# A change to a kernel

A Trainium2 kernel in raw Bass. Each change is traced through the code before it is run; then its result is given, and at the end why.

## The inputs

The reference program's inputs, by name, type and shape:

~~~text
x: float32 [8, 256, 160]
ctx_2048: float32 [8, 512, 256]
fside_S_0: float32 [256]
L0_xattn_Wq: float32 [160, 160]
L0_xattn_Wk: float32 [256, 160]
L0_xattn_Wv: float32 [256, 160]
L0_xattn_Wk_ip: float32 [256, 160]
L0_xattn_Wv_ip: float32 [256, 160]
L0_xattn_Wout: float32 [160, 160]
L0_xattn_bout: float32 [160]
L1_xattn_Wq: float32 [160, 160]
L1_xattn_Wk: float32 [160, 256]
L1_xattn_Wv: float32 [160, 256]
L1_xattn_Wk_ip: float32 [160, 256]
L1_xattn_Wv_ip: float32 [160, 256]
L1_xattn_Wo: float32 [160, 160]
L1_xattn_bo: float32 [160]
~~~

## The kernel

This version passes the check below. Parts that the changes do not touch are left out, as marked.

~~~python
from contextlib import ExitStack
import concourse.bass as bass
from concourse import mybir
F32 = mybir.dt.float32
BF16 = mybir.dt.bfloat16
ACT = mybir.ActivationFunctionType
ALU = mybir.AluOpType
AX = mybir.AxisListType.X
B, S, C, CD, L, T = 8, 256, 160, 256, 512, 77
H = 20
D = C // H
SCALE = float(D) ** -0.5
SEM_SCALE = 0.5
P = 128
LAYERS = 2
ITEMS = LAYERS * B
HG = 4
NG = H // HG
QT = S // P
KC = L // P
PARTS = 3
STACK = PARTS * PARTS * D
MROW = 96
MR = 2 * PARTS
KROWS = MROW + MR
RING = 10
FUSED = 4
VW = 32
IPC = 9
class Signal:
    def __init__(self, sem, per, unit=1):
        self.sem, self.per, self.unit = sem, per, unit
    def start(self, eng):
        eng.sem_inc(self.sem, self.per * self.unit)
# ... lines 35 to 45 stand in the diff
        def sb(name, shape, dt=F32):
            return ctx.enter_context(nc.sbuf_tensor(name, shape, dt))
        def sem(name):
            return ctx.enter_context(nc.semaphore(name))
        wkt = sb("wkt", [P, 2, 3 * P])
        wki = sb("wki", [P, 2, 3 * P])
        wvt = sb("wvt", [P, 2, LAYERS * C])
        wvi = sb("wvi", [P, 2, LAYERS * C])
        wq_sb = sb("wq_sb", [P, LAYERS, 2, 2 * P])
        wo_sb = sb("wo_sb", [P, LAYERS, NG, C])
# ... lines 56 to 64 stand in the diff
        qt32 = sb("qt32", [P, 2, S])
        gram = sb("gram", [T, L])
        e_txt = sb("e_txt", [P, QT, T])
# ... lines 68 to 70 left out
        ks = sb("ks", [P, NG, HG, L], BF16)
        qs = sb("qs", [P, NG, HG, S], BF16)
        vals = sb("vals", [P, LAYERS, B, KC + 1, C])
        vtile = sb("vtile", [P, NG, KC, HG, VW])
        probs = sb("probs", [P, RING, KC * S])
        sem_q = sb("sem_q", [P, QT, L - T])
        sem_k = sb("sem_k", [P, PARTS, KC * S], BF16)
        fused = sb("fused", [P, FUSED, L - T], BF16)
        mx = sb("mx", [P, NG, QT, 2, HG])
        mres = sb("mres", [P, QT, 2, HG])
# ... lines 81 to 87 stand in the diff
        q_parts = sb("q_parts", [P, PARTS, 2 * S], BF16)
        q_rest = sb("q_rest", [P, 2 * S])
        UNITS = ["k0", "krem", "q", "k1", "s0", "s1"]
# ... lines 91 to 95 left out
        bank = [ctx.enter_context(nc.psum_tensor(f"bank{i}", [P, 512], F32)) for i in range(2)]
        sc = [ctx.enter_context(nc.psum_tensor(f"by_key{i}", [P, 2, 512], F32)) for i in range(2)]
        pv_bank = ctx.enter_context(nc.psum_tensor("pv_bank", [P, 512], F32))
# ... lines 99 to 105 stand in the diff
        waited_pool = sem("waited_pool")
        waited_dve = sem("waited_dve")
# ... lines 108 to 119 stand in the diff
        m_split = Signal(sem("m_split"), 4 * NG)
        m_turned = Signal(sem("m_turned"), NG)
        m_row_out = Signal(sem("m_row_out"), NG)
        m_row_in = Signal(sem("m_row_in"), HG * NG, 16)
        s_ready = Signal(sem("s_ready"), H)
        probs_ready = Signal(sem("probs_ready"), H)
        v_placed = Signal(sem("v_placed"), NG)
        pv_ready = Signal(sem("pv_ready"), NG)
# ... lines 128 to 137 stand in the diff
        y_stored = Signal(sem("y_stored"), 2, 16)
        q1_mm = Signal(sem("q1_mm"), 1)
        q1_hi = Signal(sem("q1_hi"), 1)
# ... lines 141 to 159 stand in the diff
        block = ctx.enter_context(nc.Block())
        def passes(item):
            def run(eng):
                for layer in range(LAYERS):
                    n0 = layer * B
                    item(n0, layer)
                    with eng.Fori(n0 + 1, n0 + B - 1) as n:
                        item(n, layer)
                    item(n0 + B - 1, layer)
# ... lines 169 to 209 stand in the diff
                        if load_next:
                            sp.wait_ge(products.sem, products.at(b, pe_job["v4"]))
                            load_batch(b + 1)
                        sp.wait_ge(dve_prep.sem, dve_prep.at(b, dve_job["semq1"]))
                        sp.dma_start(sem_q_dram[b], sem_q[:, :, :]).then_inc(sem_q_stored.sem, 16)
                    sp.wait_ge(split_done.sem, split_done.at(b, 2 * u + 2))
                    done = unit_stored[u].sem
                    src = parts[u]
# ... lines 218 to 223 stand in the diff
                            dst = k_stack[int(name[1]), b, r, :, 0:P, :]
                            sp.dma_start(dst.rearrange("i c k -> c i k"), src).then_inc(done, 16)
                        elif name == "krem":
                            for layer in range(LAYERS):
                                dst = k_stack[layer, b, r, :, P:C, :]
                                sp.dma_start(dst.rearrange("i c k -> c i k"),
                                             src[layer * CT:(layer + 1) * CT]).then_inc(done, 16)
                        else:
                            dst = q_stack[0, b, :, r, 0:P, :]
# ... lines 233 to 243 stand in the diff
                sp.dma_start(ks[0:STACK, g, :, :], k_stack[layer, b].rearrange(
                    "j i (d h) k -> (j i d) h k", d=D)[:, HG * g:HG * g + HG, :]).then_inc(kq_in[g].sem, 16)
# ... lines 246 to 258 left out
            def item(n, layer):
                b = n - layer * B
                edge = isinstance(n, int)
                last_of_layer = edge and b == B - 1
                nxt = None if edge and n == ITEMS - 1 else ((1, 0) if last_of_layer else (layer, b + 1))
                for g in range(NG):
# ... lines 265 to 270 stand in the diff
                            sp.wait_ge(q1_stored.sem, q1_stored.at(nxt[1], 6))
                        load_kq(*nxt, g - 1)
# ... lines 273 to 298 left out
            def store_y(n, layer):
                sp.wait_ge(y_ready.sem, y_ready.at(n, 2))
                dst = (x1_dram if layer == 0 else out)[n - layer * B]
# ... lines 302 to 305 left out
            sp.wait_ge(y_stored.sem, y_stored.at(ITEMS - 1, 2))
        @block.gpsimd
# ... lines 308 to 317 stand in the diff
                    pool.wait_ge(unit_stored[u].sem, unit_stored[u].at(b, 0))
                    pool.sem_inc(waited_pool, 1)
                    pool.tensor_copy(parts[u][:, 1, :], rest[u]).then_inc(split_done.sem, 1)
# ... lines 321 to 331 left out
            def split_max(n, g):
# ... lines 333 to 344 left out
                pool.wait_ge(m_split.sem, m_split.at(n, at + 2))
                pool.sem_inc(waited_pool, 1)
# ... lines 347 to 362 stand in the diff
            for g in range(NG - 1):
                place_values(0, 0, 0, g)
            split_max(0, 0)
            def item(n, layer):
                b = n - layer * B
                edge = isinstance(n, int)
                last_of_layer = edge and b == B - 1
                nxt = None if edge and n == ITEMS - 1 else ((1, 0) if last_of_layer else (layer, b + 1))
                for g in range(NG):
# ... lines 372 to 379 left out
                    if g >= 2 and nxt is not None:
                        pool.wait_ge(pv_ready.sem, pv_ready.at(n, g - 1))
                        place_values(n + 1, *nxt, g - 2)
                    if g == NG - 1 and nxt is not None:
# ... lines 384 to 392 stand in the diff
                        pool.sem_inc(waited_pool, 1)
                        pool.tensor_copy(q_parts[:, 1, :], q_rest[:, :]).then_inc(q1_split.sem, 1)
                        pool.wait_ge(q1_split.sem, q1_split.at(n - 1, 1))
# ... lines 396 to 407 stand in the diff
                        "v2": ("d", "s1_r", 0), "txt": ("d", "k0_r", 1), "v3": ("d", "krem_r", 1),
                        "v4": ("d", "q_r", 1), "pT": ("d", "k1_r", 1), "semq0": ("a", "gram", 1),
                        "semq1": ("a", "v0", 1), "s0": ("a", "v1", 1), "s1": ("a", "v2", 1)}[name]
                sig, jobs = (act_prep, act_job) if last[0] == "a" else (dve_prep, dve_job)
                pe.wait_ge(sig.sem, sig.at(b, jobs[last[1]] - (0 if last[2] else sig.per)))
            def done(mm):
                mm.then_inc(products.sem, 1)
            with pe.Fori(0, B) as b:
                def keys(name, cols):
                    o = pbank[(pe_job[name] - 1) % 8]
                    free_bank(b, name)
                    for w, ks_ in ((wkt, slice(0, T)), (wki, slice(T, L))):
                        for a in range(2):
                            mm = pe.matmul(o[:, ks_], w[:, a, cols], ctx_sb[:, a, ks_],
                                           start=(a == 0), stop=(a == 1))
                    done(mm)
                def values(i):
                    name = f"v{i}"
                    o = pbank[(pe_job[name] - 1) % 8][:, 0:LAYERS * C]
                    free_bank(b, name)
                    w = wvt if i == 0 else wvi
                    c = max(i - 1, 0)
                    for a in range(2):
                        mm = pe.matmul(o, ctx_sb[:, a, c * P:(c + 1) * P], w[:, a, :],
                                       start=(a == 0), stop=(a == 1))
                    done(mm)
                pe.wait_ge(ctx_in.sem, ctx_in.at(b, 2))
# ... lines 435 to 440 stand in the diff
                    pe.matmul(o[:, m, :], wq_sb[:, 0, 0, m * P:(m + 1) * P], x_sb[:, 0, :], start=True, stop=False)
                    mm = pe.matmul(o[:, m, :], wq_sb[0:CT, 0, 1, m * P:(m + 1) * P], x_sb[0:CT, 1, :],
# ... lines 443 to 467 left out
                pe.wait_ge(act_prep.sem, act_prep.at(b, act_job["pT"]))
# ... lines 469 to 472 left out
                for h in range(2):
                    free_bank(b, f"s{h}")
                    for c in range(2):
                        k = 2 * h + c
                        mm = pe.matmul(pbank[6 + h][:, c * S:(c + 1) * S], gram[:, k * P:(k + 1) * P],
                                       pT_txt[:, :], start=True, stop=True)
                    done(mm)
# ... lines 480 to 541 stand in the diff
                for m in range(2):
                    o = misc[:, m * S:(m + 1) * S]
                    pe.matmul(o, wq_sb[:, 1, 0, m * P:(m + 1) * P], y_sb[:, 0, :], start=True, stop=False)
                    mm = pe.matmul(o, wq_sb[0:CT, 1, 1, m * P:(m + 1) * P], y_sb[0:CT, 1, :],
# ... lines 546 to 577 stand in the diff
                        if g == 2 and q1_here(n, layer):
                            pe.wait_ge(q1_rest.sem, q1_rest.at(n - 1, 1))
# ... lines 580 to 599 stand in the diff
                    mm = pe.matmul(misc[0:c1 - c0, m * S:(m + 1) * S], wo_sb[:, 1, g, c0:c1],
                                   hs[:, g, :], start=(g == 0), stop=(g == NG - 1))
            mm.then_inc(y_mm.sem, 1)
        @block.scalar
# ... lines 604 to 610 stand in the diff
                    return pbank[(pe_job[name] - 1) % 8]
                def copy(name, dst, src, **kw):
                    return act.activation(dst, src, kw.pop("func", ACT.Copy), **kw).then_inc(act_prep.sem, 1)
# ... lines 614 to 616 left out
                def values(i):
                    act.wait_ge(products.sem, products.at(b, pe_job[f"v{i}"]))
                    keep = {"scale": rows_sb[:, i:i + 1]} if i < 2 else {}
                    copy("v", vals[:, :, bass.ds(b, 1), i, :].rearrange("p l a c -> p (l a) c"),
                         bank_of(f"v{i}")[:, 0:LAYERS * C].rearrange("p (l c) -> p l c", l=LAYERS), **keep)
# ... lines 622 to 632 left out
                act.wait_ge(products.sem, products.at(b, pe_job["gram"]))
# ... lines 634 to 640 left out
                for i in range(3, 5):
                    values(i)
                act.wait_ge(products.sem, products.at(b, pe_job["pT"]))
# ... lines 644 to 659 stand in the diff
                act.activation(mrow[:, :], misc[0:MR * HG, :].bitcast(BF16)[:, 0:S], ACT.Copy)\
                    .then_inc(m_row_out.sem, 1)
            def copy_pv(n, g):
                act.wait_ge(pv_ready.sem, pv_ready.at(n, g + 1))
                act.wait_ge(hs_ready.sem, hs_ready.at(n, g))
                act.activation(pv_sb[:, :], pv_bank[:, 0:S], ACT.Copy).then_inc(pv_copied.sem, 1)
            take_m_rows(0, 0)
# ... lines 667 to 674 stand in the diff
                        copy_pv(n - 1, NG - 1)
                    if g < NG - 1:
# ... lines 677 to 684 stand in the diff
                        act.activation(q_parts[:, 0, :], misc[:, :], ACT.Copy).then_inc(q1_hi.sem, 1)
            passes(item)(act)
            copy_pv(ITEMS - 1, NG - 1)
        @block.vector
# ... lines 689 to 695 stand in the diff
                def take_rest(u):
                    name = UNITS[u]
                    dve.wait_ge(act_prep.sem, act_prep.at(b, act_job[name + "_hi"]))
# ... lines 699 to 708 left out
                dve.wait_ge(act_prep.sem, act_prep.at(b, act_job["e1"]))
# ... lines 710 to 714 left out
                dve.wait_ge(sem_q_stored.sem, sem_q_stored.at(b, 0))
                for t in range(QT):
                    dve.wait_ge(products.sem, products.at(b, pe_job[f"semq{t}"]))
# ... lines 718 to 743 stand in the diff
                dve.wait_ge(y_stored.sem, y_stored.at(n, 0))
                for m, rows in enumerate((P, CT)):
                    dve.scalar_tensor_tensor(out=y_sb[0:rows, m, :], in0=misc[0:rows, m * S:(m + 1) * S],
# ... lines 747 to 769 stand in the diff
                        dve.wait_ge(q1_hi.sem, q1_hi.at(n - 1, 1))
                        dve.wait_ge(q1_split.sem, q1_split.at(n - 1, 0))
                        dve.tensor_tensor(q_rest[:, :], misc[:, :], q_parts[:, 0, :], ALU.subtract)\
# ... lines 773 to 778 stand in the diff
           L1_xattn_Wv_ip, L1_xattn_Wo, L1_xattn_bo):
    import numpy as np
# ... lines 781 to 798 left out
    kind = np.zeros((MR, L), f)
    kind[:PARTS, :T] = -1
    kind[PARTS:, T:] = -1
    ones = np.zeros((P, KC, VW), f)
# ... lines 803 to 819 stand in the diff
        "wv_ip": np.concatenate([np.asarray(L0_xattn_Wv_ip), np.asarray(L1_xattn_Wv_ip).T], axis=1),
        "wq": wq,
        "wo": np.stack([by_value_rows(L0_xattn_Wout), by_value_rows(np.asarray(L1_xattn_Wo).T)]),
        "bo": np.stack([np.asarray(L0_xattn_bout), np.asarray(L1_xattn_bo)]),
# ... lines 824 to 830 stand in the diff
    nc = bacc.Bacc("TRN2", target_bir_lowering=False, num_devices=1)
    args = [nc.dram_tensor(k, v.shape, mybir.dt.from_np(v.dtype), kind="ExternalInput").ap()
# ... lines 833 to 837 left out
~~~

## The check

Each version is built for the chip and then run in the instruction-level simulator with its race detector on. The run must end, and the outputs must be finite and agree with the reference within bounds. A version can fail by a data race, a semaphore race, a deadlock, NaN or inf, wrong values, a read of memory that it has not written, or a refusal by the build. The simulator fills memory that was never written with NaN and refuses most reads of bytes that still belong to an earlier tile.

## Change 1, to the kernel above

~~~diff
--- before.py
+++ after.py
@@ -35,11 +35,12 @@
     def at(self, turn, count):
         return turn * (self.per * self.unit) + (self.per + count) * self.unit
 def build(nc, xT, ctxT, mask, wk_text, wk_ip, wv_text, wv_ip, wq, wo, bo,
-          ident, key_kind, value_ones, den_of, first_rows, out):
+          ident, key_kind, value_ones, den_pick, first_rows, out):
     k_stack = nc.dram_tensor("k_stack", (LAYERS, B, PARTS, PARTS, D * H, L), BF16, kind="Internal").ap()
     q_stack = nc.dram_tensor("q_stack", (LAYERS, B, PARTS, PARTS, D * H, S), BF16, kind="Internal").ap()
     sem_q_dram = nc.dram_tensor("sem_q_dram", (B, P, QT, L - T), F32, kind="Internal").ap()
     sem_k_dram = nc.dram_tensor("sem_k_dram", (B, P, PARTS, KC * S), BF16, kind="Internal").ap()
+    sem_k32_dram = nc.dram_tensor("sem_k32_dram", (B, P, KC * S), F32, kind="Internal").ap()
     x1_dram = nc.dram_tensor("x1_dram", (B, C, S), F32, kind="Internal").ap()
     CT = C - P
     with ExitStack() as ctx:
@@ -56,9 +57,9 @@
         bo_sb = sb("bo_sb", [P, LAYERS, 2])
         id_f = sb("id_f", [P, P])
         id_b = sb("id_b", [P, P], BF16)
-        den_sb = sb("den_sb", [P, P])
+        pick_sb = sb("pick_sb", [P, 2 * HG])
         rows_sb = sb("rows_sb", [P, 2])
-        mask_sb = sb("mask_sb", [P, S])
+        mask_sb = sb("mask_sb", [P, LAYERS, QT])
         ctx_sb = sb("ctx_sb", [P, 2, L])
         x_sb = sb("x_sb", [P, 2, S])
         kt32 = sb("kt32", [P, 2, T])
@@ -81,7 +82,9 @@
         mpart = sb("mpart", [P, QT, 2, PARTS, HG], BF16)
         mrow = sb("mrow", [MR * HG, S], BF16)
         pv_sb = sb("pv_sb", [P, S])
-        inv = sb("inv", [P, S])
+        inv = sb("inv", [P, QT, HG, 2])
+        inv_wide = sb("inv_wide", [P, QT, HG, VW])
+        sem_k32 = sb("sem_k32", [P, KC * S])
         hs = sb("hs", [P, NG, S])
         res = sb("res", [P, 2, S])
         y_sb = sb("y_sb", [P, 2, S])
@@ -99,7 +102,8 @@
         misc = ctx.enter_context(nc.psum_tensor("misc", [P, 512], F32))
         pbank = [sc[0][:, 0, :], sc[0][:, 1, :], sc[1][:, 0, :], sc[1][:, 1, :],
                  bank[0][:, :], bank[1][:, :], pv_bank[:, :], misc[:, :]]
-        consts_in = sem("consts_in")
+        keys_in = sem("keys_in")
+        weights_in = sem("weights_in")
         init_done = sem("init_done")
         kinds_in = sem("kinds_in")
         id_b_ready = sem("id_b_ready")
@@ -108,12 +112,13 @@
         ctx_in = Signal(sem("ctx_in"), 2, 16)
         x_in = Signal(sem("x_in"), 2, 16)
         products = Signal(sem("products"), 16)
-        act_prep = Signal(sem("act_prep"), 18)
+        act_prep = Signal(sem("act_prep"), 20)
         dve_prep = Signal(sem("dve_prep"), 13)
         split_done = Signal(sem("split_done"), 12)
         unit_stored = [Signal(sem(f"stored_{u}"), k, 16) for u, k in zip(UNITS, (3, 6, 6, 3, 1, 1))]
         sem_q_stored = Signal(sem("sem_q_stored"), 1, 16)
-        prep_signals = [ctx_in, x_in, products, act_prep, dve_prep, split_done, sem_q_stored, *unit_stored]
+        sem_k32_stored = Signal(sem("sem_k32_stored"), 1, 16)
+        prep_signals = [ctx_in, x_in, products, act_prep, dve_prep, split_done, sem_q_stored, sem_k32_stored, *unit_stored]
         kq_in = [Signal(sem(f"kq_in{g}"), 2, 16) for g in range(NG)]
         a_ready = Signal(sem("a_ready"), 2 * H)
         a_taken = Signal(sem("a_taken"), 2 * H)
@@ -128,10 +133,12 @@
         pv_copied = Signal(sem("pv_copied"), NG)
         den_ready = Signal(sem("den_ready"), NG)
         inv_ready = Signal(sem("inv_ready"), NG)
-        hs_unmasked = Signal(sem("hs_unmasked"), NG)
+        inv_widened = Signal(sem("inv_widened"), NG)
+        scale_ready = Signal(sem("scale_ready"), NG)
+        s_added = Signal(sem("s_added"), 2 * NG)
         hs_ready = Signal(sem("hs_ready"), NG)
         sem_q_in = Signal(sem("sem_q_in"), 1, 16)
-        sem_k_in = Signal(sem("sem_k_in"), 1, 16)
+        sem_k_in = Signal(sem("sem_k_in"), 2, 16)
         res_in = Signal(sem("res_in"), 2, 16)
         y_mm = Signal(sem("y_mm"), 1)
         y_ready = Signal(sem("y_ready"), 2)
@@ -141,19 +148,19 @@
         q1_rest = Signal(sem("q1_rest"), 1)
         q1_split = Signal(sem("q1_split"), 2)
         q1_stored = Signal(sem("q1_stored"), 6, 16)
-        pe_signals = [a_ready, m_turned, s_ready, pv_ready, den_ready, y_mm, q1_mm, products]
+        pe_signals = [a_ready, m_turned, s_ready, pv_ready, den_ready, scale_ready, y_mm, q1_mm, products]
         act_signals = [act_prep, m_row_out, probs_ready, pv_copied, q1_hi]
-        dve_signals = [dve_prep, a_taken, inv_ready, y_ready, q1_rest]
-        pool_signals = [split_done, m_split, v_placed, hs_unmasked, hs_ready, q1_split]
-        dma_signals = [ctx_in, x_in, *unit_stored, sem_q_stored, *kq_in, m_row_in, sem_q_in, sem_k_in,
+        dve_signals = [dve_prep, a_taken, s_added, inv_ready, hs_ready, y_ready, q1_rest]
+        pool_signals = [split_done, m_split, v_placed, inv_widened, q1_split]
+        dma_signals = [ctx_in, x_in, *unit_stored, sem_q_stored, sem_k32_stored, *kq_in, m_row_in, sem_q_in, sem_k_in,
                        res_in, y_stored, q1_stored]
-        N_CONST = 7 + 5 * LAYERS + HG
+        N_WEIGHTS = 6 + 5 * LAYERS
         pe_job = {n: i + 1 for i, n in enumerate(
             ["k0", "krem", "q", "k1", "gram", "v0", "v1", "v2",
              "txt", "v3", "v4", "pT", "semq0", "semq1", "s0", "s1"])}
         act_job = {n: i + 1 for i, n in enumerate(
             ["k0_32", "k0_hi", "krem_32", "krem_hi", "q_32", "q_hi", "k1_hi", "gram", "v0", "v1", "v2",
-             "e0", "e1", "v3", "v4", "pT", "s0_hi", "s1_hi"])}
+             "e0", "e1", "v3", "v4", "pT", "s0_32", "s0_hi", "s1_32", "s1_hi"])}
         dve_job = {n: i + 1 for i, n in enumerate(
             ["k0_r", "krem_r", "q_r", "k1_r", "max", "nmax", "rsum", "p0", "p1", "semq0", "semq1",
              "s0_r", "s1_r"])}
@@ -169,41 +176,37 @@
             return run
         def q1_here(n, layer):
             return (layer == 0 and not (isinstance(n, int) and n == 0)) or (isinstance(n, int) and n == B)
+        def made(layer, j):
+            return (2, 1, 4, 3)[j] if layer == 0 else j + 1
         def y_here(n):
             return not (isinstance(n, int) and n == 0)
         @block.sync
         def _(sp):
             for s in dma_signals:
                 s.start(sp)
-            def const(dst, src):
-                sp.dma_start(dst, src).then_inc(consts_in, 16)
-            const(wkt[:, :, :], wk_text.rearrange("(a p) c -> p a c", p=P))
-            const(wki[:, :, :], wk_ip.rearrange("(a p) c -> p a c", p=P))
+            def load_batch(b):
+                sp.dma_start(ctx_sb[:, 0, :], ctxT[b, 0:P, :]).then_inc(ctx_in.sem, 16)
+                sp.dma_start(ctx_sb[:, 1, :], ctxT[b, P:CD, :]).then_inc(ctx_in.sem, 16)
+                sp.dma_start(x_sb[:, 0, :], xT[b, 0:P, :]).then_inc(x_in.sem, 16)
+                sp.dma_start(x_sb[0:CT, 1, :], xT[b, P:C, :]).then_inc(x_in.sem, 16)
+            def const(dst, src, arrived=weights_in):
+                sp.dma_start(dst, src).then_inc(arrived, 16)
+            const(wkt[:, :, :], wk_text.rearrange("(a p) c -> p a c", p=P), keys_in)
+            const(wki[:, :, :], wk_ip.rearrange("(a p) c -> p a c", p=P), keys_in)
+            load_batch(0)
             for layer in range(LAYERS):
                 const(wq_sb[:, layer, 0, :], wq[layer, 0:P, :])
                 const(wq_sb[0:CT, layer, 1, :], wq[layer, P:C, :])
             const(wvt[:, :, :], wv_text.rearrange("(a p) c -> p a c", p=P))
             const(wvi[:, :, :], wv_ip.rearrange("(a p) c -> p a c", p=P))
             const(id_f[:, :], ident)
-            const(den_sb[:, :], den_of)
             const(rows_sb[:, :], first_rows)
+            const(pick_sb[:, :], den_pick)
             for layer in range(LAYERS):
                 const(wo_sb[:, layer, :, :], wo[layer])
                 const(bo_sb[:, layer, 0:1], bo[layer, 0:P].rearrange("(p a) -> p a", a=1))
                 const(bo_sb[0:CT, layer, 1:2], bo[layer, P:C].rearrange("(p a) -> p a", a=1))
-            sp.wait_ge(init_done, 4)
-            for j in range(HG):
-                const(mask_sb[VW * j + IPC:VW * j + IPC + D, :],
-                      mask.rearrange("(a s) -> a s", a=1).broadcast_to((D, S)))
-            for g in range(NG):
-                for j in range(HG):
-                    sp.dma_start(ks[MROW:KROWS, g, j, :], key_kind).then_inc(kinds_in, 16)
-                    sp.dma_start(vtile[:, g, :, j, :], value_ones).then_inc(kinds_in, 16)
-            def load_batch(b):
-                sp.dma_start(ctx_sb[:, 0, :], ctxT[b, 0:P, :]).then_inc(ctx_in.sem, 16)
-                sp.dma_start(ctx_sb[:, 1, :], ctxT[b, P:CD, :]).then_inc(ctx_in.sem, 16)
-                sp.dma_start(x_sb[:, 0, :], xT[b, 0:P, :]).then_inc(x_in.sem, 16)
-                sp.dma_start(x_sb[0:CT, 1, :], xT[b, P:C, :]).then_inc(x_in.sem, 16)
+            const(mask_sb[:, 0, :], mask)
             def store_batch(b, load_next):
                 for u, name in enumerate(UNITS):
                     if name == "s0":
@@ -218,6 +221,8 @@
                     if name in ("s0", "s1"):
                         h = int(name[1])
                         sp.dma_start(sem_k_dram[b, :, :, h * L:(h + 1) * L], src).then_inc(done, 16)
+                        if name == "s1":
+                            sp.dma_start(sem_k32_dram[b], sem_k32[:, :]).then_inc(sem_k32_stored.sem, 16)
                         continue
                     for r in range(PARTS):
                         if name in ("k0", "k1"):
@@ -233,11 +238,15 @@
                             sp.dma_start(dst.rearrange("j c k -> c j k"), src[:, :, 0:S]).then_inc(done, 16)
                             dst = q_stack[0, b, :, r, P:C, :]
                             sp.dma_start(dst.rearrange("j c k -> c j k"), src[0:CT, :, S:2 * S]).then_inc(done, 16)
-            load_batch(0)
             with sp.Fori(0, B - 1) as b:
                 store_batch(b, True)
             store_batch(B - 1, False)
-            for s in (*unit_stored, sem_q_stored):
+            sp.wait_ge(init_done, 5)
+            for g in range(NG):
+                for j in range(HG):
+                    sp.dma_start(ks[MROW:KROWS, g, j, :], key_kind).then_inc(kinds_in, 16)
+                    sp.dma_start(vtile[:, g, :, j, :], value_ones).then_inc(kinds_in, 16)
+            for s in (*unit_stored, sem_q_stored, sem_k32_stored):
                 sp.wait_ge(s.sem, s.at(B - 1, s.per))
             sp.wait_ge(kinds_in, 2 * H * 16)
             def load_kq(layer, b, g):
@@ -265,6 +274,8 @@
                     if g == 0 and layer == 0:
                         sp.wait_ge(s_ready.sem, s_ready.at(n, 0))
                         sp.dma_start(sem_k[:, :, :], sem_k_dram[b]).then_inc(sem_k_in.sem, 16)
+                        sp.wait_ge(s_added.sem, s_added.at(n, 0))
+                        sp.dma_start(sem_k32[:, :], sem_k32_dram[b]).then_inc(sem_k_in.sem, 16)
                     if g >= 1 and nxt is not None:
                         sp.wait_ge(s_ready.sem, s_ready.at(n, HG * g))
                         if g == 1 and nxt[0] == 1:
@@ -308,10 +319,11 @@
         def _(pool):
             for s in pool_signals:
                 s.start(pool)
-            pool.memset(mask_sb[:, :], 1.0).then_inc(init_done, 1)
+            pool.memset(mask_sb[:, 1, :], 1.0).then_inc(init_done, 1)
+            pool.memset(gram[:, 0:T], 0.0).then_inc(init_done, 1)
             pool.memset(ks[:, :, :, :], 0.0).then_inc(init_done, 1)
             pool.memset(qs[:, :, :, :], 0.0).then_inc(init_done, 1)
-            pool.memset(gram[:, 0:T], 0.0).then_inc(init_done, 1)
+            pool.memset(inv_wide[:, :, :, :], 0.0).then_inc(init_done, 1)
             with pool.Fori(0, B) as b:
                 for u, name in enumerate(UNITS):
                     pool.wait_ge(dve_prep.sem, dve_prep.at(b, dve_job[name + "_r"]))
@@ -347,16 +359,16 @@
                 pool.tensor_copy(part(1), r1).then_inc(s, 1)
                 pool.wait_ge(m_split.sem, m_split.at(n, at + 3))
                 pool.tensor_tensor(part(2), r1, part(1), ALU.subtract).then_inc(s, 1)
-            def normalise(n, layer, g):
+            def widen(n, layer, g):
                 pool.wait_ge(inv_ready.sem, inv_ready.at(n, g + 1))
-                pool.wait_ge(y_mm.sem, y_mm.at(n, 0))
-                pool.tensor_tensor(hs[:, g, :], pv_sb[:, :], inv[:, :], ALU.mult)\
-                    .then_inc((hs_unmasked if layer == 0 else hs_ready).sem, 1)
-                if layer == 0:
-                    pool.wait_ge(hs_unmasked.sem, hs_unmasked.at(n, g + 1))
-                    pool.wait_ge(consts_in, N_CONST * 16)
-                    pool.tensor_tensor(hs[:, g, :], hs[:, g, :], mask_sb[:, :], ALU.mult)\
-                        .then_inc(hs_ready.sem, 1)
+                pool.wait_ge(scale_ready.sem, scale_ready.at(n, g))
+                pool.sem_inc(waited_pool, 1)
+                shape = (P, QT, HG, IPC)
+                pool.tensor_copy(inv_wide[:, :, :, 0:IPC], inv[:, :, :, 0:1].broadcast_to(shape))
+                pool.tensor_tensor(inv_wide[:, :, :, IPC:2 * IPC], inv[:, :, :, 1:2].broadcast_to(shape),
+                                   mask_sb[:, layer, :].rearrange("p (t a b) -> p t a b", a=1, b=1)
+                                   .broadcast_to(shape), ALU.mult).then_inc(inv_widened.sem, 1)
+            pool.wait_ge(weights_in, N_WEIGHTS * 16)
             for s in (act_prep,):
                 pool.wait_ge(s.sem, s.at(B - 1, act_job["s1_hi"]))
             pool.wait_ge(kinds_in, 2 * H * 16)
@@ -384,9 +396,9 @@
                         pool.wait_ge(pv_ready.sem, pv_ready.at(n, NG - 1))
                         place_values(n + 1, *nxt, NG - 2)
                     if g > 0:
-                        normalise(n, layer, g - 1)
+                        widen(n, layer, g - 1)
                     elif not (edge and n == 0):
-                        normalise(n - 1, 0 if edge and n == B else layer, NG - 1)
+                        widen(n - 1, 0 if edge and n == B else layer, NG - 1)
                     if g == 1 and q1_here(n, layer):
                         pool.wait_ge(q1_rest.sem, q1_rest.at(n - 1, 1))
                         pool.wait_ge(q1_stored.sem, q1_stored.at(n - 1, 0))
@@ -396,12 +408,12 @@
                         pool.tensor_tensor(q_parts[:, 2, :], q_rest[:, :], q_parts[:, 1, :],
                                            ALU.subtract).then_inc(q1_split.sem, 1)
             passes(item)(pool)
-            normalise(ITEMS - 1, 1, NG - 1)
+            widen(ITEMS - 1, 1, NG - 1)
         @block.tensor
         def _(pe):
             for s in pe_signals:
                 s.start(pe)
-            pe.wait_ge(consts_in, N_CONST * 16)
+            pe.wait_ge(keys_in, 2 * 16)
             def free_bank(b, name):
                 last = {"k0": ("a", "e1", 0), "krem": ("a", "v3", 0), "q": ("a", "v4", 0), "k1": ("a", "pT", 0),
                         "gram": ("d", "semq0", 0), "v0": ("d", "semq1", 0), "v1": ("d", "s0_r", 0),
@@ -435,6 +447,7 @@
                 keys("k0", slice(0, P))
                 keys("krem", slice(2 * P, 3 * P))
                 free_bank(b, "q")
+                pe.wait_ge(weights_in, N_WEIGHTS * 16)
                 pe.wait_ge(x_in.sem, x_in.at(b, 2))
                 o = pbank[2].rearrange("p (a s) -> p a s", a=2)
                 for m in range(2):
@@ -480,62 +493,78 @@
             pe.wait_ge(dve_prep.sem, dve_prep.at(B - 1, dve_prep.per))
             pe.wait_ge(act_prep.sem, act_prep.at(B - 1, act_prep.per))
             pe.wait_ge(id_b_ready, 1)
-            def by_query(n, g, j):
-                if j == 0:
+            def by_query(n, g, i):
+                if i == 0:
                     pe.wait_ge(kq_in[g].sem, kq_in[g].at(n, 2))
-                for t in range(QT):
-                    i = 2 * HG * g + 2 * j + t
-                    pe.wait_ge(a_taken.sem, a_taken.at(n, i - 1))
-                    pe.matmul(bank[t][:, :], qs[0:MROW, g, j, t * P:(t + 1) * P], ks[0:MROW, g, j, :],
-                              start=True, stop=True).then_inc(a_ready.sem, 1)
+                j, t = divmod(i, QT)
+                pe.wait_ge(a_taken.sem, a_taken.at(n, 2 * HG * g + i - 1))
+                pe.matmul(bank[t][:, :], qs[0:MROW, g, j, t * P:(t + 1) * P], ks[0:MROW, g, j, :],
+                          start=True, stop=True).then_inc(a_ready.sem, 1)
             def by_key(n, layer, g, j):
                 h = HG * g + j
                 o = sc[j % 2]
-                if j == 0:
+                here = layer == 0 and j % 2 == 0
+                if made(layer, j) == 1:
                     pe.wait_ge(m_row_in.sem, m_row_in.at(n, HG * (g + 1)))
-                    if g == 0 and layer == 0:
-                        pe.wait_ge(sem_k_in.sem, sem_k_in.at(n, 1))
-                pe.wait_ge(probs_ready.sem, probs_ready.at(n, h - 1))
+                if g == 0 and here and j == 0:
+                    pe.wait_ge(sem_k_in.sem, sem_k_in.at(n, 2))
+                if layer == 0 and j % 2:
+                    pe.wait_ge(s_added.sem, s_added.at(n, 2 * g + j // 2))
+                else:
+                    pe.wait_ge(probs_ready.sem, probs_ready.at(n, h - 1))
                 for half_ in range(2):
                     for c in range(2):
                         k = 2 * half_ + c
                         mm = pe.matmul(o[:, half_, c * S:(c + 1) * S], ks[0:KROWS, g, j, k * P:(k + 1) * P],
-                                       qs[0:KROWS, g, j, :], start=(layer == 1 or c == 0), stop=(layer == 1),
-                                       skip_group_check=(layer == 0))
-                    if layer == 0:
+                                       qs[0:KROWS, g, j, :], start=(not here or c == 0), stop=not here,
+                                       skip_group_check=here)
+                    if here:
                         for i in range(PARTS):
                             mm = pe.matmul(o[:, half_, :], id_b[:, :], sem_k[:, i, half_ * L:(half_ + 1) * L],
                                            start=False, stop=(i == PARTS - 1), skip_group_check=True)
                 mm.then_inc(s_ready.sem, 1)
-            def times_values(n, g):
-                pe.wait_ge(probs_ready.sem, probs_ready.at(n, HG * (g + 1)))
-                pe.wait_ge(inv_ready.sem, inv_ready.at(n, g))
-                pe.wait_ge(v_placed.sem, v_placed.at(n, g + 1))
-                for c in range(KC):
+            def times_values(n, g, chunks):
+                if 0 in chunks:
+                    pe.wait_ge(probs_ready.sem, probs_ready.at(n, HG * (g + 1)))
+                    pe.wait_ge(hs_ready.sem, hs_ready.at(n, g))
+                    pe.wait_ge(v_placed.sem, v_placed.at(n, g + 1))
+                for c in chunks:
                     for j in range(HG):
                         mm = pe.matmul(pv_bank[VW * j:VW * (j + 1), 0:S], vtile[:, g, c, j, :],
                                        probs[:, (HG * g + j) % RING, c * S:(c + 1) * S],
                                        start=(c == 0), stop=(c == KC - 1))
-                mm.then_inc(pv_ready.sem, 1)
+                if KC - 1 in chunks:
+                    mm.then_inc(pv_ready.sem, 1)
             def denominators(n, g):
                 pe.wait_ge(pv_copied.sem, pv_copied.at(n, g + 1))
-                pe.matmul(pv_bank[:, S:2 * S], den_sb[:, :], pv_sb[:, :], start=True, stop=True)\
-                    .then_inc(den_ready.sem, 1)
-            def turn_max(n, g, after=None):
+                for t in range(QT):
+                    mm = pe.matmul(pv_bank[:, S + t * 2 * HG:S + (t + 1) * 2 * HG], pv_sb[:, t * P:(t + 1) * P],
+                                   pick_sb[:, :], start=True, stop=True)
+                mm.then_inc(den_ready.sem, 1)
+            def turn_inverses(n, g):
+                pe.wait_ge(inv_widened.sem, inv_widened.at(n, g + 1))
+                for t in range(QT):
+                    mm = pe.transpose(pv_bank[:, S + t * P:S + (t + 1) * P],
+                                      inv_wide[:, t, :, :].rearrange("p h r -> p (h r)"), id_f[:, :])
+                mm.then_inc(scale_ready.sem, 1)
+            def turn_max(n, g):
                 pe.wait_ge(m_split.sem, m_split.at(n, 4 * (g + 1)))
                 pe.wait_ge(m_row_out.sem, m_row_out.at(n, g))
                 for t in range(QT):
                     mm = pe.transpose(misc[0:MR * HG, :].bitcast(BF16)[:, t * P:(t + 1) * P],
                                       mpart[:, t, :, :, :].rearrange("p a b c -> p (a b c)"), id_b[:, :])
                 mm.then_inc(m_turned.sem, 1)
-            def project_out(n, layer):
-                pe.wait_ge(hs_ready.sem, hs_ready.at(n, NG))
-                pe.wait_ge(m_row_out.sem, m_row_out.at(n + 1, 2))
-                for m, (c0, c1) in enumerate(((0, P), (P, C))):
-                    for g in range(NG):
-                        mm = pe.matmul(misc[0:c1 - c0, m * S:(m + 1) * S], wo_sb[:, layer, g, c0:c1],
-                                       hs[:, g, :], start=(g == 0), stop=(g == NG - 1))
-                mm.then_inc(y_mm.sem, 1)
+            def project_out(n, layer, steps):
+                if 0 in steps:
+                    pe.wait_ge(hs_ready.sem, hs_ready.at(n, NG))
+                    pe.wait_ge(m_row_out.sem, m_row_out.at(n + 1, 2))
+                for step in steps:
+                    m, g = divmod(step, NG)
+                    c0, c1 = ((0, P), (P, C))[m]
+                    mm = pe.matmul(misc[0:c1 - c0, m * S:(m + 1) * S], wo_sb[:, layer, g, c0:c1],
+                                   hs[:, g, :], start=(g == 0), stop=(g == NG - 1))
+                if 2 * NG - 1 in steps:
+                    mm.then_inc(y_mm.sem, 1)
             def project_q1(n):
                 pe.wait_ge(y_ready.sem, y_ready.at(n, 2))
                 pe.wait_ge(m_row_out.sem, m_row_out.at(n + 1, 3))
@@ -546,32 +575,39 @@
                                    start=False, stop=True)
                 mm.then_inc(q1_mm.sem, 1)
             for g in range(2):
-                for j in range(HG):
-                    by_query(0, g, j)
+                for i in range(QT * HG):
+                    by_query(0, g, i)
             turn_max(0, 0)
             def item(n, layer):
-                b = n - layer * B
                 edge = isinstance(n, int)
                 final = edge and n == ITEMS - 1
+                heads = (1, 0, 3, 2) if layer == 0 else (0, 1, 2, 3)
                 for g in range(NG):
                     ahead = (n, g + 2) if g + 2 < NG else (None if final else (n + 1, g + 2 - NG))
                     before = (n, g - 1) if g > 0 else (None if edge and n == 0 else (n - 1, NG - 1))
-                    def a(j):
+                    def a(i):
                         if ahead is not None:
-                            by_query(*ahead, j)
+                            by_query(*ahead, i)
+                    def values(*chunks):
+                        if before:
+                            times_values(*before, chunks)
                     if g == 0:
                         a(0)
+                        values(0, 1)
                         a(1)
-                        if before:
-                            times_values(*before)
-                        by_key(n, layer, g, 0)
-                        by_key(n, layer, g, 1)
+                        values(2, 3)
+                        by_key(n, layer, g, heads[0])
+                        a(2)
+                        by_key(n, layer, g, heads[1])
                     else:
-                        by_key(n, layer, g, 0)
+                        by_key(n, layer, g, heads[0])
                         a(0)
-                        by_key(n, layer, g, 1)
+                        by_key(n, layer, g, heads[1])
                         a(1)
-                        times_values(*before)
+                        values(0, 1)
+                        a(2)
+                        values(2, 3)
+                    a(3)
                     if g < NG - 1:
                         if g == 1 and y_here(n):
                             pe.wait_ge(y_ready.sem, y_ready.at(n - 1, 2))
@@ -580,20 +616,29 @@
                         turn_max(n, g + 1)
                     elif not final:
                         turn_max(n + 1, 0)
-                    by_key(n, layer, g, 2)
-                    a(2)
+                    by_key(n, layer, g, heads[2])
+                    a(4)
                     if before:
                         denominators(*before)
-                    by_key(n, layer, g, 3)
-                    a(3)
+                    by_key(n, layer, g, heads[3])
+                    a(5)
+                    if before:
+                        turn_inverses(*before)
+                    a(6)
                     if g == 0 and y_here(n):
-                        project_out(n - 1, 0 if edge and n == B else layer)
+                        out_layer = 0 if edge and n == B else layer
+                        project_out(n - 1, out_layer, range(0, NG))
+                        a(7)
+                        project_out(n - 1, out_layer, range(NG, 2 * NG))
+                    else:
+                        a(7)
                     if g == 1 and q1_here(n, layer):
                         project_q1(n - 1)
             passes(item)(pe)
             n = ITEMS - 1
-            times_values(n, NG - 1)
+            times_values(n, NG - 1, range(KC))
             denominators(n, NG - 1)
+            turn_inverses(n, NG - 1)
             pe.wait_ge(hs_ready.sem, hs_ready.at(n, NG))
             for m, (c0, c1) in enumerate(((0, P), (P, C))):
                 for g in range(NG):
@@ -604,7 +649,7 @@
         def _(act):
             for s in act_signals:
                 s.start(act)
-            act.wait_ge(consts_in, N_CONST * 16)
+            act.wait_ge(weights_in, N_WEIGHTS * 16)
             act.activation(id_b[:, :], id_f[:, :], ACT.Copy).then_inc(id_b_ready, 1)
             with act.Fori(0, B) as b:
                 def bank_of(name):
@@ -644,16 +689,22 @@
                 copy("pT", pT_txt[:, :], bank_of("pT")[0:T, 0:S])
                 for h in range(2):
                     act.wait_ge(products.sem, products.at(b, pe_job[f"s{h}"]))
+                    act.wait_ge(sem_k32_stored.sem, sem_k32_stored.at(b, 0))
+                    copy("s32", sem_k32[:, h * L:(h + 1) * L], bank_of(f"s{h}"))
                     high_part(4 + h)
             for s in unit_stored:
                 act.wait_ge(s.sem, s.at(B - 1, s.per))
             act.wait_ge(split_done.sem, split_done.at(B - 1, split_done.per))
-            def exponentials(n, g, j):
+            def exponentials(n, layer, g, j):
                 h = HG * g + j
-                act.wait_ge(s_ready.sem, s_ready.at(n, h + 1))
-                act.wait_ge(pv_ready.sem, pv_ready.at(n, (h - RING) // HG + 1))
-                act.activation(probs[:, h % RING, :], sc[j % 2][:, :, :].rearrange("p a b -> p (a b)"),
-                               ACT.Exp, scale=SCALE).then_inc(probs_ready.sem, 1)
+                if layer == 0 and j % 2:
+                    act.wait_ge(s_added.sem, s_added.at(n, 2 * g + j // 2 + 1))
+                    src = probs[:, h % RING, :]
+                else:
+                    act.wait_ge(s_ready.sem, s_ready.at(n, HG * g + made(layer, j)))
+                    act.wait_ge(pv_ready.sem, pv_ready.at(n, (h - RING) // HG + 1))
+                    src = sc[j % 2][:, :, :].rearrange("p a b -> p (a b)")
+                act.activation(probs[:, h % RING, :], src, ACT.Exp, scale=SCALE).then_inc(probs_ready.sem, 1)
             def take_m_rows(n, g):
                 act.wait_ge(m_turned.sem, m_turned.at(n, g + 1))
                 act.wait_ge(m_row_in.sem, m_row_in.at(n, HG * g))
@@ -667,8 +718,8 @@
             def item(n, layer):
                 edge = isinstance(n, int)
                 for g in range(NG):
-                    exponentials(n, g, 0)
-                    exponentials(n, g, 1)
+                    exponentials(n, layer, g, 0)
+                    exponentials(n, layer, g, 1)
                     if g > 0:
                         copy_pv(n, g - 1)
                     elif not (edge and n == 0):
@@ -677,8 +728,8 @@
                         take_m_rows(n, g + 1)
                     elif not (edge and n == ITEMS - 1):
                         take_m_rows(n + 1, 0)
-                    exponentials(n, g, 2)
-                    exponentials(n, g, 3)
+                    exponentials(n, layer, g, 2)
+                    exponentials(n, layer, g, 3)
                     if g == 1 and q1_here(n, layer):
                         act.wait_ge(q1_mm.sem, q1_mm.at(n - 1, 1))
                         act.wait_ge(q1_stored.sem, q1_stored.at(n - 1, 0))
@@ -689,7 +740,7 @@
         def _(dve):
             for s in dve_signals:
                 s.start(dve)
-            dve.wait_ge(consts_in, N_CONST * 16)
+            dve.wait_ge(weights_in, N_WEIGHTS * 16)
             with dve.Fori(0, B) as b:
                 def bank_of(name):
                     return pbank[(pe_job[name] - 1) % 8]
@@ -718,26 +769,39 @@
                     dve.tensor_copy(sem_q[:, t, :], bank_of(f"semq{t}")[:, 0:L - T]).then_inc(dve_prep.sem, 1)
                 for u in range(4, 6):
                     take_rest(u)
-            def maxima(n, layer, g, j):
-                if layer == 0 and g == 0 and j == 0:
+            def maxima(n, layer, g, i):
+                j, t = divmod(i, QT)
+                if layer == 0 and g == 0 and i == 0:
                     dve.wait_ge(sem_q_in.sem, sem_q_in.at(n, 1))
-                for t in range(QT):
-                    i = 2 * HG * g + 2 * j + t
-                    dve.wait_ge(a_ready.sem, a_ready.at(n, i + 1))
-                    dve.tensor_reduce(mx[:, g, t, 0, j:j + 1], bank[t][:, 0:T], AX, ALU.max)
-                    if layer == 0:
-                        dve.wait_ge(a_taken.sem, a_taken.at(n, i + 1 - FUSED))
-                        dve.sem_inc(waited_dve, 1)
-                        dve.tensor_tensor_reduce(fused[:, i % FUSED, :], bank[t][:, T:L], sem_q[:, t, :], 1.0,
-                                                 -3.0e38, ALU.add, ALU.max, mx[:, g, t, 1, j:j + 1])\
-                            .then_inc(a_taken.sem, 1)
-                    else:
-                        dve.tensor_reduce(mx[:, g, t, 1, j:j + 1], bank[t][:, T:L], AX, ALU.max)\
-                            .then_inc(a_taken.sem, 1)
+                i += 2 * HG * g
+                dve.wait_ge(a_ready.sem, a_ready.at(n, i + 1))
+                dve.tensor_reduce(mx[:, g, t, 0, j:j + 1], bank[t][:, 0:T], AX, ALU.max)
+                if layer == 0:
+                    dve.wait_ge(a_taken.sem, a_taken.at(n, i + 1 - FUSED))
+                    dve.sem_inc(waited_dve, 1)
+                    dve.tensor_tensor_reduce(fused[:, i % FUSED, :], bank[t][:, T:L], sem_q[:, t, :], 1.0,
+                                             -3.0e38, ALU.add, ALU.max, mx[:, g, t, 1, j:j + 1])\
+                        .then_inc(a_taken.sem, 1)
+                else:
+                    dve.tensor_reduce(mx[:, g, t, 1, j:j + 1], bank[t][:, T:L], AX, ALU.max)\
+                        .then_inc(a_taken.sem, 1)
             def invert(n, g):
                 dve.wait_ge(den_ready.sem, den_ready.at(n, g + 1))
-                dve.wait_ge(hs_ready.sem, hs_ready.at(n, g))
-                dve.reciprocal(inv[:, :], pv_bank[:, S:2 * S]).then_inc(inv_ready.sem, 1)
+                dve.wait_ge(inv_widened.sem, inv_widened.at(n, g))
+                dve.reciprocal(inv[:, :, :, :].rearrange("p t h k -> p (t h k)"),
+                               pv_bank[:, S:S + QT * 2 * HG]).then_inc(inv_ready.sem, 1)
+            def normalise(n, g):
+                dve.wait_ge(scale_ready.sem, scale_ready.at(n, g + 1))
+                dve.tensor_tensor(hs[:, g, :], pv_sb[:, :], pv_bank[:, S:2 * S], ALU.mult)\
+                    .then_inc(hs_ready.sem, 1)
+            def add_semantic(n, g, j):
+                h = HG * g + j
+                if g == 0 and j == 1:
+                    dve.wait_ge(sem_k_in.sem, sem_k_in.at(n, 2))
+                dve.wait_ge(s_ready.sem, s_ready.at(n, HG * g + made(0, j)))
+                dve.wait_ge(pv_ready.sem, pv_ready.at(n, (h - RING) // HG + 1))
+                dve.tensor_tensor(probs[:, h % RING, :], sc[1][:, :, :].rearrange("p a b -> p (a b)"),
+                                  sem_k32[:, :], ALU.add).then_inc(s_added.sem, 1)
             def finish(n, layer):
                 dve.wait_ge(y_mm.sem, y_mm.at(n, 1))
                 dve.wait_ge(res_in.sem, res_in.at(n, 2))
@@ -747,23 +811,30 @@
                                              scalar=bo_sb[0:rows, layer, m:m + 1], in1=res[0:rows, m, :],
                                              op0=ALU.add, op1=ALU.add).then_inc(y_ready.sem, 1)
             for g in range(2):
-                for j in range(HG):
-                    maxima(0, 0, g, j)
+                for i in range(QT * HG):
+                    maxima(0, 0, g, i)
             def item(n, layer):
                 edge = isinstance(n, int)
                 final = edge and n == ITEMS - 1
                 next_layer = 1 if edge and n == B - 1 else layer
                 for g in range(NG):
                     ahead = (n, layer, g + 2) if g + 2 < NG else (None if final else (n + 1, next_layer, g + 2 - NG))
-                    for j in range(HG - 1):
-                        if ahead is not None:
-                            maxima(*ahead, j)
-                    if g > 0:
-                        invert(n, g - 1)
-                    elif not (edge and n == 0):
-                        invert(n - 1, NG - 1)
-                    if ahead is not None:
-                        maxima(*ahead, HG - 1)
+                    before = (n, g - 1) if g > 0 else (None if edge and n == 0 else (n - 1, NG - 1))
+                    def a(*which):
+                        for i in which:
+                            if ahead is not None:
+                                maxima(*ahead, i)
+                    a(0)
+                    if layer == 0:
+                        add_semantic(n, g, 1)
+                    a(1, 2, 3, 4)
+                    if layer == 0:
+                        add_semantic(n, g, 3)
+                    if before:
+                        invert(*before)
+                    a(5, 6, 7)
+                    if before:
+                        normalise(*before)
                     if g == 0 and y_here(n):
                         finish(n - 1, 0 if edge and n == B else layer)
                     if g == 1 and q1_here(n, layer):
@@ -773,6 +844,7 @@
                             .then_inc(q1_rest.sem, 1)
             passes(item)(dve)
             invert(ITEMS - 1, NG - 1)
+            normalise(ITEMS - 1, NG - 1)
             finish(ITEMS - 1, 1)
 def kernel(x, ctx_2048, fside_S_0, L0_xattn_Wq, L0_xattn_Wk, L0_xattn_Wv, L0_xattn_Wk_ip, L0_xattn_Wv_ip,
            L0_xattn_Wout, L0_xattn_bout, L1_xattn_Wq, L1_xattn_Wk, L1_xattn_Wv, L1_xattn_Wk_ip,
@@ -803,17 +875,17 @@
     ones[:T, 0, D] = 1
     ones[T:, 0, IPC + D] = 1
     ones[:, 1:, IPC + D] = 1
-    den_of = np.zeros((P, P), f)
-    for m in range(P):
-        r = m % VW
-        den_of[m - r + (IPC + D if IPC <= r <= IPC + D else D), m] = 1
+    den_pick = np.zeros((P, HG, 2), f)
+    for h in range(HG):
+        den_pick[VW * h + D, h, 0] = 1
+        den_pick[VW * h + IPC + D, h, 1] = 1
     first_rows = np.zeros((P, 2), f)
     first_rows[:T, 0] = 1
     first_rows[T:, 1] = 1
     arrays = {
         "xT": np.asarray(x).transpose(0, 2, 1),
         "ctxT": np.asarray(ctx_2048).transpose(0, 2, 1),
-        "mask": np.asarray(fside_S_0),
+        "mask": np.asarray(fside_S_0).reshape(QT, P).T,
         "wk_text": side_by_side(L0_xattn_Wk, np.asarray(L1_xattn_Wk).T),
         "wk_ip": side_by_side(L0_xattn_Wk_ip, np.asarray(L1_xattn_Wk_ip).T),
         "wv_text": np.concatenate([np.asarray(L0_xattn_Wv), np.asarray(L1_xattn_Wv).T], axis=1),
@@ -824,7 +896,7 @@
         "ident": np.eye(P, dtype=f),
         "key_kind": kind.astype(mybir.dt.np(BF16)),
         "value_ones": ones,
-        "den_of": den_of,
+        "den_pick": den_pick.reshape(P, 2 * HG),
         "first_rows": first_rows,
     }
     arrays = {k: np.ascontiguousarray(v) for k, v in arrays.items()}
~~~

### Trace

1. Hunks in order.
- `den_of` becomes `den_pick`; DRAM `sem_k32_dram` is added.
- SBUF: `pick_sb` [P,8] replaces `den_sb`, `mask_sb` becomes [P,2,2], `inv` becomes [P,2,4,2], and `inv_wide` and `sem_k32` are new.
- `consts_in` splits into `keys_in` and `weights_in`. `act_prep` is 20 per batch, `sem_k_in` 2 per item. `inv_widened`, `scale_ready` and `s_added` are new. `hs_ready` moves from Pool to DVE.
- SP: constants are reordered, `init_done` is now waited at 5 and after the batches, and `sem_k32` is stored and reloaded.
- Pool: memsets are reordered, and `normalise` becomes `widen`.
- PE: `by_query` works per matrix, layer 0 heads run 1,0,3,2, `times_values` and `project_out` are split, and `turn_inverses` is new.
- ACT: an fp32 copy into `sem_k32`, and odd layer 0 heads read `probs` in place.
- DVE: `maxima` per matrix, plus `add_semantic`, `normalise` and a new order.
- Host: `den_pick` and a transposed mask.

2. Constant counts. `keys_in` gets wkt and wki, 2 x 16. `weights_in` gets wq 4, wvt and wvi 2, id_f, rows and pick 3, wo and bo 6, mask 1, which makes 16. `N_WEIGHTS = 6 + 5 * LAYERS` is 16. `act_job` lists 20 names. These agree.

3. Does the `gram` memset still reach its readers in order? Earlier, `sp.wait_ge(init_done, 4)` preceded the mask DMAs, so the full `consts_in` count implied the memsets. Now PE waits only on `keys_in`, then `weights_in`, and neither follows `init_done`. PE reads `gram[:, k * P:(k + 1) * P]` for s0 in batch 0. The printed waits before it are on ACT, DVE and DMA signals; the PE, ACT and DVE preparation lines partly left out could carry an edge from Pool. The question stays open as a possible race on `gram[:, 0:T]`. The `ks` and `qs` rows are safe: SP waits `init_done` 5 before `kinds_in` and `load_kq`.

4. `sem_k32`. ACT copies s0_32 and s1_32 after `sem_k32_stored.at(b, 0)`. SP stores it after `split_done` reaches its twelfth step, which follows s1_r, s1_hi and so s1_32. In the items SP reloads it after `s_added.at(n, 0)`, and readers wait `sem_k_in.at(n, 2)`, the full 32 for the item. With both DMAs in flight on one semaphore, the full total is still sound.

5. Layer 0 score banks. PE makes heads 1,0,3,2; `made(0, j)` is 2,1,4,3, so DVE waits 4g+1 for head 1 and ACT waits 4g+2 for head 0. Head 1 of group g waits `s_added` 2g, so the prior use of `sc[1]` has been read. Head 3 waits 2g+1. Even heads wait `probs_ready` h-1, which covers head h-2 on `sc[0]`. At n=8, j=1 waits `probs_ready.at(8, 0)`, all of item 7, which includes its last add. Ring slots: h=17 shares slot 7 with h=7, and waits (17-10)//4+1 = 2, group 1 finished. The slot is free.

6. Denominators. lhsT is `pv_sb[:, t*P:(t+1)*P]` and rhs is `pick_sb` [128,8], giving [128 queries, 8] at column S+8t. Two of these are 16 columns, equal to `inv`'s t,h,k order. `inv_wide` rows 0 to 8 get the text inverse, 9 to 17 the image inverse times mask, and 18 to 31 stay 0 from the memset. The host mask `reshape(QT, P).T` matches partition p, tile t. `widen` waits `inv_ready` and the previous `scale_ready`, and its weights wait stands before the items. Operands have three free dims and are SBUF only, so GpSimd is legal. `normalise` takes one PSUM input, which the Trainium skill's PSUM page allows for VectorE.

7. `pv_bank` sharing. ACT's copy precedes `denominators` through `pv_copied`. DVE's reciprocal precedes `turn_inverses` through `inv_ready` and `inv_widened`. DVE's multiply precedes the next `times_values` through `hs_ready.at(n, g)`. No two engines overlap there.

8. `normalise` lost `y_mm.at(n, 0)`. Can `hs` of group 0 of item n be overwritten before `project_out(n-1)` has read it? DVE runs `finish(n-1)`, which waits `y_mm.at(n-1, 1)`, at the end of iteration g=0. `normalise(n, 0)` comes in iteration g=1. The overwrite is ordered.

9. Queue cycles, middle of an iteration. DVE runs matrix 0, add 1, matrices 1 to 4, add 3, `invert`, matrices 5 to 7, `normalise`. PE at g>=1 runs head 1, a(0), head 0, a(1), values, a(2), values, a(3), the max turn, head 3, a(4), denominators, head 2, a(5), `turn_inverses`, a(6), a(7). a(3) needs two matrices taken; DVE takes matrix 1 after add 1, whose head is already issued. a(5) needs four taken, all before add 3. `turn_inverses` needs `invert`, which stands before matrix 5. No cycle at g>=1.

10. First trip, n=0, g=0: `before` is None and `y_here(0)` is False, so PE takes the `else: a(7)` branch. Item 0 passes through g=4.

11. n=1, g=0. `before` is (0,4) and `ahead` is (1,2). After a(6), PE runs
`project_out(n - 1, out_layer, range(0, NG))`
and only then `a(7)`. Step 0 is in the range, so PE first executes `pe.wait_ge(hs_ready.sem, hs_ready.at(n, NG))` with n=0. That value is 0*5 + 5 + 5 = 10. The start gave 5 and the normalises of groups 0 to 3 of item 0 (DVE iterations g=1 to 4) give 4, so the semaphore stands at 9.

12. The tenth increment is `normalise(0, 4)` on DVE in the same iteration, placed after `a(5, 6, 7)`. The last of those is `maxima(1, 0, 2, 7)`: i becomes 7+16 = 23, and it waits `a_ready.at(1, 24)`, which is 40+40+24 = 104. `a_ready` rises once per `by_query`. By its a(6), PE has issued 40 for item 0 and 16+7 = 23 for item 1, so it stands at 40+40+23 = 103. The missing one is PE's `a(7)`, behind the project wait.

13. Can anything else release either side? `hs_ready` is incremented only in DVE's `normalise`, since Pool's increments were removed. `a_ready` is incremented only in `by_query`. Both streams are in program order, and the DVE wait precedes `normalise` in its own stream. So PE waits for `hs_ready` 10, DVE waits for `a_ready` 104, and each holds the instruction the other needs. Pool and ACT then starve. This holds for any timing.

14. Tail and splits, briefly. Splitting `times_values` by chunks leaves one open group per quadrant of `pv_bank`, with queries going to other banks. The tail calls for item 15 match `normalise(ITEMS - 1, NG - 1)`. Neither adds a fault.

15. Weighing. The PE and DVE cycle at item 1, g=0 is certain on every schedule. The `gram` memset order is an earlier but only possible fault, since left-out lines may close it. The forecast is a hang: `project_out`'s first half waits for a normalise that DVE performs only after the matrix PE issues behind it.

Verdict before the run: it deadlocks (chance of passing: 3 in 100).

### Result

The version failed with a data race.

~~~text
RaceCondition: Single-core race (core 0)
READ(gram) without proper synchronization with prior op WRITE(gram) which is Pool instruction #6, but this READ is only synchronized with Pool instructions through #4.
Prior Instruction I-941 :  PL Memset out=[dt.float32@gram_set:[[512, 77], [1, 77]]] mode=Const constant=0  update:S[init_done]++1
Current Instruction I-2062 :  PE Matmult wait:S[act_prep]>=R[PE_tmp_2059] out=[dt.float32@pv_bank_set:[[512, 128], [1, 256]]] in=[dt.float32@pT_txt_set:[[256, 77], [1, 256]], dt.float32@gram_set:[[512, 77], [1, 128]]] start_tensor_calc=True stop_tensor_calc=True tile_size=(128, 128) tile_position=(0, 0) 
~~~

## Trying a fix

Step 3 found this: Pool #6 is the `gram[:, 0:T]` memset, I-2062 PE's s0 read, synchronized only through Pool #4. PE needs `init_done` at 5 before that read; placed there, early products stay early. Steps 11 to 13 found a hidden cycle: `normalise` must precede matrix 7.

~~~diff
--- before.py
+++ after.py
@@ -484,4 +484,5 @@
                     done(pe.matmul(pbank[4 + t][:, 0:L - T], pT_txt[:, t * P:(t + 1) * P], gram[:, T:L],
                                    start=True, stop=True))
+                pe.wait_ge(init_done, 5)
                 for h in range(2):
                     free_bank(b, f"s{h}")
@@ -833,7 +834,8 @@
                     if before:
                         invert(*before)
-                    a(5, 6, 7)
+                    a(5, 6)
                     if before:
                         normalise(*before)
+                    a(7)
                     if g == 0 and y_here(n):
                         finish(n - 1, 0 if edge and n == B else layer)
~~~

All five memsets increment `init_done`, none waits on PE, and the count never falls, so the wait is safe in every batch. `normalise` needs `turn_inverses`, issued before a(6), so `hs_ready` reaches 10 before matrix 7 is needed and PE can pass `project_out`. `finish` still follows matrix 7. The remaining risk is a later race or wrong value in the many rewritten item-phase handoffs, some of which rest on lines left out; passing is likelier. Chance of passing: 77 in 100.

The patched version passed the check.

The pass confirms the order from the `gram` memset to PE; the cycle hunk was not tested alone, and nothing was run on a chip. The race is cured with more order than needed: "PE needs `init_done` at 5" is false, since only the `gram` increment matters, the second that Pool issues, so at 5 s0 also waits for three memsets it never reads. "`normalise` must precede matrix 7" is too strong: PE's `a(7)` could instead precede `project_out`'s first half.

## Why change 1 failed

The deciding rule is the message's ordering rule. The Trainium skill's architecture page agrees that engines order only through semaphores and calls unsynced access a real hazard. Before the change, SP issued the mask DMAs after `sp.wait_ge(init_done, 4)`, and PE waited for the full `consts_in`, which includes them. On a chip the early, short memset likely lands first, but nothing guarantees it (not run).

The trace in hindsight. Step 3 found the place and left it open: "The question stays open as a possible race". Step 15 then ranked it below the hang as "earlier but only possible". That ranking was wrong. The race sits in the first batch, before any item runs, and the detector judges missing order, whatever the timing.

The printed lines pointed that way. In the failing version `init_done` is waited only after `store_batch(B - 1, False)`. Printed waits such as `sem_k32_stored.at(b, 0)` and `sem_q_stored.at(b, 0)` need only the start value when b is 0, so they carry nothing from Pool.

The cycle of steps 11 to 13 recounts correctly, but the failing run stopped at the race before reaching it. The patched version lacks it, since `normalise` now stands before `a(7)`. No run had the race closed and the cycle left in, so none showed the hang.

To carry over. When a change splits or moves a wait, list every write that the old wait covered through another engine, and find an ordering edge, kept or new, from each write to the first later access of its bytes on each engine, the writer's own included. A missing edge in the preparation phase ranks ahead of a hang in the later item loop.
